# A change to a kernel

A Trainium2 kernel in raw Bass. Each change is traced through the code before it is run; then its result is given, and at the end why.

## The inputs

From the reference program:

~~~python
kernel_name = 'mk_decoder_postln_d2_seqx_r8_d26d7b'
~~~

The reference program's inputs, by name, type and shape:

~~~text
x: float32 [8, 256, 256]
ctx_2048: float32 [8, 64, 256]
L0_attn_in_proj_w: float32 [10272, 256]
L0_attn_conv_w: float32 [6144, 1, 4]
L0_attn_conv_b: float32 [6144]
L0_attn_dt_bias: float32 [32]
L0_attn_A_log: float32 [32]
L0_attn_D: float32 [32]
L0_attn_norm_w: float32 [4096]
L0_attn_out_proj_w: float32 [256, 4096]
L0_xattn_Wq: float32 [256, 256]
L0_xattn_bq: float32 [256]
L0_xattn_Wkv: float32 [256, 512]
L0_xattn_bkv: float32 [512]
L0_xattn_Wp: float32 [256, 256]
L0_xattn_bp: float32 [256]
L0_ffn_gate_w: float32 [704, 256]
L0_ffn_up_w: float32 [704, 256]
L0_ffn_down_w: float32 [256, 704]
L0_ffn_gate_s: float32 [704]
L0_ffn_up_s: float32 [704]
L0_ffn_down_s: float32 [256]
L1_attn_w_norm: float32 [256]
L1_attn_w_qkv: float32 [384, 256]
L1_attn_w_out: float32 [256, 256]
L1_xattn_Wq: float32 [256, 256]
L1_xattn_Wk: float32 [256, 256]
L1_xattn_Wv: float32 [256, 256]
L1_ffn_gate_w: float32 [64, 256]
L1_ffn_w_gate_up: float32 [64, 352, 256]
L1_ffn_w_down: float32 [64, 256, 176]
L1_ffn_ws_gate_up: float32 [704, 256]
L1_ffn_ws_down: float32 [256, 352]
~~~

## The kernel

This version passes the check below. Parts that the changes do not touch are left out, as marked.

~~~python
from contextlib import ExitStack
import numpy as np
import concourse.bass as bass
import concourse.mybir as mybir
F32 = mybir.dt.float32
BF16 = mybir.dt.bfloat16
ALU = mybir.AluOpType
ACT = mybir.ActivationFunctionType
AX = mybir.AxisListType
P = 128
E = 256
KE = E // P
B, S = 8, 256
# ... lines 14 to 18 left out
H, HP, N, G, CK = 32, 128, 128, 8, 4
I = H * HP
HG = H // G
# ... lines 22 to 25 left out
GH = G // 2
NP = B // 2
# ... lines 28 to 192 left out
def pair_turns(eng, slot, ahead):
# ... lines 194 to 196 left out
    def groups(g2, last):
        for at in range(B):
            slot([turn(g2, at + k, last) if not (last and at + k >= B) else None for k in range(ahead + 1)])
    for t in range(-ahead, 0):
        slot([Pair(0, t + k) if t + k >= 0 else None for k in range(ahead + 1)])
# ... lines 202 to 204 left out
def mamba_bc(nc, a, r, half, cb):
    with ExitStack() as ctx, ExitStack() as ctx2:
# ... lines 207 to 244 left out
        def _(pool):
# ... lines 246 to 251 left out
            def slot(s):
                pool.wait_ge(kept, LEAD + s[0].n + 1)
                for u in range(2):
                    pool.tensor_tensor(rows(s[0], u), rows(s[0], u), mask[:], ALU.mult)
            pair_turns(pool, slot, 0)
        @block.tensor
        def _(pe):
# ... lines 259 to 276 left out
            def slot(s):
                if s[2]:
                    project(s[2])
                if s[0]:
                    cross(s[0])
            pair_turns(pe, slot, AHEAD)
        @block.scalar
        def _(act):
# ... lines 285 to 293 left out
            def silu(s):
# ... lines 295 to 303 left out
            def slot(s):
                if s[2]:
                    tap(s[2])
                if s[0]:
                    keep(s[0])
                if s[1]:
                    silu(s[1])
            pair_turns(act, slot, AHEAD)
        @block.vector
        def _(dve):
            dve.drain().then_inc(convolved, LEAD)
            def slot(s):
                s = s[0]
                loads(dve, s)
                for c in range(BC):
                    dve.wait_ge(tapped, LEAD + s.n * BC + c + 1)
                    conv_taps(dve, pre[s.par][c], ps[s.par][c], par[s.pg][:, c, :], 0, None).then_inc(convolved, 1)
            pair_turns(dve, slot, 0)
# ... lines 322 to 327 left out
STEPS = [Step(n) for n in range(GH * NP)]
def head_slots(first, last, body):
    for k in range(first, len(STEPS) * HG + last):
        body(k)
def at_head(h):
    return (STEPS[h // HG], h % HG, h) if 0 <= h < len(STEPS) * HG else None
def mamba_heads(nc, a, r, half, cum_rows, dtc, cb):
    with ExitStack() as ctx, ExitStack() as ctx2:
# ... lines 336 to 346 left out
        w_in = [sb(f"w{i}", [P, KE, HG, XG, HP], F32) for i in range(2)]
        w_out = [sb(f"wo{i}", [P, HG, E]) for i in range(2)]
        par = [sb(f"par{i}", [P, HG, NPAR]) for i in range(2)]
        dskip = [sb(f"d{i}", [P, HG]) for i in range(2)]
        cumb = [sb(f"cumb{i}", [P, HG, 2, S]) for i in range(2)]
        sel = [sb(f"sel{i}", [P, TW, 2, HG]) for i in range(2)]
        less = [sb(f"less{i}", [P, TW, HG]) for i in range(2)]
        decay = [sb(f"decay{i}", [P, 2, TRI]) for i in range(HG)]
        pre = [sb(f"pre{i}", [P, 2, S]) for i in range(2)]
        xs = [sb(f"xs{i}", [P, 2 * S]) for i in range(HG)]
        gate = [sb(f"gate{i}", [P, 2 * S]) for i in range(HG)]
        halves = sb("halves", [P, HG])
# ... lines 359 to 363 left out
        hh = [sb(f"h{i}", [P, 2 * S]) for i in range(HG)]
        sq = [sb(f"sq{i}", [P, 2 * S]) for i in range(2)]
        sqs = [sb(f"sqs{i}", [P, 2 * S]) for i in range(2)]
        var = sb("var", [P, TW])
        rstd = sb("rstd", [P, TW])
        px = [psum(f"px{i}", [P, 2, S]) for i in range(2)]
        pz = psum("pz", [P, 2 * S])
        pxt = psum("pxt", [P, TW, HP])
        py = psum("py", [P, 2, S])
        po = [psum(f"po{i}", [P, TPB, E]) for i in range(2)]
        pss = psum("pss", [P, 512])
        loaded = [sem(f"loaded{i}") for i in range(2)]
        cums = [sem(f"cums{i}") for i in range(2)]
        scaled = sem("wout_scaled")
        picked = sem("picked")
        argued = sem("argued")
        decayed = sem("decayed")
        projected = sem("projected")
        gprojected = sem("gprojected")
        tapped = sem("tapped")
        gated = sem("gated")
        opened = sem("opened")
        tanhed = sem("tanhed")
        convolved = sem("convolved")
        silued = sem("silued")
        turned = sem("turned")
        weighed = sem("weighed")
        matched = sem("matched")
        scanned = sem("scanned")
        finished = sem("finished")
        squared = sem("squared")
        totalled = sem("totalled")
        pooled = sem("pooled")
        outed = sem("outed")
        vared = sem("vared")
        rooted = sem("rooted")
        added = sem("added")
        block = ctx2.enter_context(nc.Block())
        def slot(parts, k):
            for ahead, part in parts:
                if at_head(k + ahead):
                    part(*at_head(k + ahead))
        @block.sync
        def _(sp):
            def group(s):
                pg = s.pg
                after(sp, added, (s.g - 1) * NP)
                g = s.g * 2 + half
                sp.dma_start(w_in[pg][:], a["w_xg"][g]).then_inc(loaded[pg], 16)
                sp.dma_start(w_out[pg][:], a["w_out"][g]).then_inc(loaded[pg], 16)
                sp.dma_start(par[pg][:], a["h_par"][g]).then_inc(loaded[pg], 16)
                sp.dma_start(dskip[pg][:], a["d_skip"][g].partition_broadcast(P)).then_inc(loaded[pg], 16)
            def cum(s):
                after(sp, decayed, (s.n - 1) * HG)
                sp.dma_start(cumb[s.vb][:].rearrange("p j u l -> p j (u l)"),
                             cum_rows[bass.ds((s.g * 2 + half) * HG, HG), bass.ds(s.p * 2 * S, 2 * S)].partition_broadcast(P)).then_inc(cums[s.vb], 16)
            for s in STEPS:
                if s.p == 0:
                    group(s)
                cum(s)
            sp.wait_ge(added, len(STEPS))
        @block.gpsimd
        def _(pool):
            pool.memset(halves[:], 0.5)
            pool.drain()
            def group(s):
                pg = s.pg
                pool.wait_ge(loaded[pg], (s.g2 + 1) * 64)
                pool.tensor_tensor(dskip[pg][:], dskip[pg][:], halves[:], ALU.mult)
                pool.tensor_tensor(w_out[pg][:], w_out[pg][:], par[pg][:, :, CK + 1:CK + 2].to_broadcast([P, HG, E]),
                                   ALU.mult).then_inc(scaled, 1)
            def match(s, j, h):
                after(pool, scanned, h - 1)
                pool.wait_ge(decayed, h + 1)
                cbj = cb[:, s.p * GH + j, :, :]
                pool.tensor_tensor(mix[j % 2][:], decay[j][:], cbj, ALU.mult).then_inc(matched, 1)
            def total(s, j, h):
                if j:
                    pool.drain()
                    pool.wait_ge(squared, h + 1)
                    pool.tensor_tensor(sqs[s.vb][:], sqs[s.vb][:], sq[j % 2][:], ALU.add).then_inc(totalled, 1)
            def root(s):
                pool.wait_ge(vared, s.n + 1)
# ... lines 447 to 457 stand in the diff
        @block.tensor
        def _(pe):
            def project(s, j, h):
                if s.p == 0 and j == 0:
                    pe.wait_ge(loaded[s.pg], (s.g2 + 1) * 64)
                after(pe, convolved, h - 1)
                for k in range(KE):
                    mm = pe.matmul(px[j % 2][:].rearrange("p u l -> p (u l)"), w_in[s.pg][:, k, j, 0, :],
                                   r.xT[:, k, s.p * 2 * S:(s.p + 1) * 2 * S], start=(k == 0), stop=(k == KE - 1))
                mm.then_inc(projected, 1)
                after(pe, opened, h)
                for k in range(KE):
                    mm = pe.matmul(pz[:], w_in[s.pg][:, k, j, 1, :], r.xT[:, k, s.p * 2 * S:(s.p + 1) * 2 * S],
                                   start=(k == 0), stop=(k == KE - 1))
                mm.then_inc(gprojected, 1)
            def scan(s, j, h):
                pe.wait_ge(weighed, h + 1)
                pe.wait_ge(matched, h + 1)
                after(pe, finished, h)
                for u in range(2):
                    pe.matmul(py[:, u, :], xt[j % 2][:, u * TPB, :], mix[j % 2][:, u, 0:S], start=True, stop=False)
                    mm = pe.matmul(py[:, u, P:S], xt[j % 2][:, u * TPB + 1, :], mix[j % 2][:, u, S:TRI], start=False, stop=True)
                mm.then_inc(scanned, 1)
            def turn(s, j, h):
                pe.wait_ge(silued, h + 1)
                after(pe, weighed, h)
                for t in range(TW):
                    mm = pe.transpose(pxt[:, t, :], xs[j][:, t * P:(t + 1) * P], r.ident[:])
                mm.then_inc(turned, 1)
            def out(s, j, h):
                pe.wait_ge(finished, h + 1)
                if j == 0:
                    after(pe, added, s.n)
                    pe.wait_ge(scaled, s.g + 1)
                for t in range(TW):
                    mm = pe.matmul(po[t // TPB][:, t % TPB, :], hh[j][:, t * P:(t + 1) * P], w_out[s.pg][:, j, :],
                                   start=(j == 0 and t % TPB == 0), stop=(j == HG - 1), skip_group_check=True)
                mm.then_inc(outed, 1)
                if j == HG - 1:
                    pe.wait_ge(totalled, (s.n + 1) * (HG - 1))
                    after(pe, vared, s.n)
                    for t in range(TW):
                        mm = pe.matmul(pss[:, t:t + 1], sqs[s.vb][:, t * P:(t + 1) * P], r.ones[:, 0:1], start=True, stop=True)
                    mm.then_inc(pooled, 1)
            parts = ((3, project), (1, scan), (2, turn), (-1, out))
            head_slots(-3, 1, lambda k: slot(parts, k))
        @block.scalar
        def _(act):
            def decays(s, j, h):
                act.wait_ge(argued, h + 1)
                for u in range(2):
                    act.activation(decay[j][:, u, P:S], cumb[s.vb][:, j, u, P:S], ACT.Exp, bias=less[s.vb][:, u * TPB, j:j + 1])
                    for b in range(TPB):
                        own = decay[j][:, u, 2 * b * P:(2 * b + 1) * P]
                        ins = act.activation(own, own, ACT.Exp, bias=less[s.vb][:, u * TPB + b, j:j + 1])
                ins.then_inc(decayed, 1)
            def square(s, j, h):
                act.wait_ge(finished, h + 1)
                if j == 0:
                    after(act, pooled, s.n - 1)
                    act.activation(sqs[s.vb][:], hh[j][:], ACT.Square).then_inc(squared, 1)
                else:
                    after(act, totalled, s.n * (HG - 1) + (0, 0, -1, 1)[j])
                    act.activation(sq[j % 2][:], hh[j][:], ACT.Square).then_inc(squared, 1)
            def activate(s, j, h):
                if s.p == 0 and j == 0:
                    act.wait_ge(loaded[s.pg], (s.g2 + 1) * 64)
                act.wait_ge(projected, h + 1)
                after(act, silued, h - 1)
                act.activation(pre[j % 2][:], px[j % 2][:], ACT.Identity,
                               bias=par[s.pg][:, j, CK:CK + 1], scale=par[s.pg][:, j, CK - 1:CK]).then_inc(tapped, 1)
                act.wait_ge(gprojected, h + 1)
                after(act, opened, h - 1)
                act.activation(tz[j % 2][:], pz[:], ACT.Tanh, scale=0.5).then_inc(gated, 1)
            def weigh(s, j, h):
                after(act, scanned, h - 1)
                act.wait_ge(turned, h + 1)
                for t in range(TW):
                    ins = act.activation(xt[j % 2][:, t, :], pxt[:, t, :], ACT.Copy, scale=sel[s.vb][:, t, 0, j:j + 1])
                ins.then_inc(weighed, 1)
            def tanh(s, j, h):
                act.wait_ge(convolved, h + 1)
                act.activation(tx[j % 2][:], pre[j % 2][:].rearrange("p u l -> p (u l)"), ACT.Tanh, scale=0.5).then_inc(tanhed, 1)
            parts = ((2, decays), (0, square), (3, activate), (2, weigh), (3, tanh))
            head_slots(-3, 0, lambda k: slot(parts, k))
        @block.vector
        def _(dve):
            def select(s):
                at = (s.g * 2 + half) * HG
                rows = dtc[:, s.p * TW:(s.p + 1) * TW, :].rearrange("p t (c h) -> p t c h", c=2)[:, :, :, at:at + HG]
                dve.tensor_scalar(less[s.vb][:], rows[:, :, 1, :], -1.0, None, ALU.mult)
                ins = dve.tensor_copy(sel[s.vb][:], rows)
                ins.then_inc(picked, 1)
            def conv(s, j, h):
                if s.p == 0 and j == 0:
                    dve.wait_ge(loaded[s.pg], (s.g2 + 1) * 64)
                dve.wait_ge(tapped, h + 1)
                conv_taps(dve, pre[j % 2], px[j % 2], par[s.pg][:, j, :], 0, None).then_inc(convolved, 1)
            def open_(s, j, h):
                dve.wait_ge(gated, h + 1)
                dve.scalar_tensor_tensor(out=gate[j][:], in0=tz[j % 2][:], scalar=1.0, in1=pz[:],
                                         op0=ALU.add, op1=ALU.mult).then_inc(opened, 1)
            def silu(s, j, h):
                dve.wait_ge(tanhed, h + 1)
                dve.scalar_tensor_tensor(out=xs[j][:], in0=tx[j % 2][:], scalar=1.0, in1=pre[j % 2][:].rearrange("p u l -> p (u l)"),
                                         op0=ALU.add, op1=ALU.mult).then_inc(silued, 1)
            def argue(s, j, h):
                dve.wait_ge(cums[s.vb], (s.g * (NP // 2) + s.two + 1) * 16)
                after(dve, matched, h - HG + 1)
                own = decay[j][:].rearrange("p u (b l) -> p u b l", l=P)[:, :, 0:3:2, :]
                cum = cumb[s.vb][:, j, :, :].rearrange("p u (b l) -> p u b l", l=P)
                lim = sel[s.vb][:, :, 1, j].rearrange("p (u b) -> p u b", b=TPB)[:, :, :, None].to_broadcast([P, 2, TPB, P])
                dve.tensor_tensor(own, cum, lim, ALU.min).then_inc(argued, 1)
            def finish(s, j, h):
                if j == 0:
                    dve.wait_ge(scaled, s.g + 1)
                dve.wait_ge(scanned, h + 1)
                dve.scalar_tensor_tensor(out=y[:], in0=xs[j][:], scalar=dskip[s.pg][:, j:j + 1], in1=py[:].rearrange("p u l -> p (u l)"),
                                         op0=ALU.mult, op1=ALU.add)
                dve.drain()
                after(dve, outed, h - HG + 1)
                dve.tensor_tensor(hh[j][:], y[:], gate[j][:], ALU.mult).then_inc(finished, 1)
            def variance(s):
                dve.wait_ge(pooled, s.n + 1)
                after(dve, rooted, s.n)
                dve.tensor_scalar(var[:], pss[:, 0:TW], 1.0 / GS, 4 * MAMBA_EPS, ALU.mult, ALU.add).then_inc(vared, 1)
            def add(s):
                dve.wait_ge(rooted, s.n + 1)
                for t in range(TW):
                    row = r.x[:, s.p * TW + t, :]
                    ins = dve.scalar_tensor_tensor(out=row, in0=po[t // TPB][:, t % TPB, :], scalar=rstd[:, t:t + 1], in1=row,
                                                   op0=ALU.mult, op1=ALU.add)
# ... lines 590 to 604 stand in the diff
def norm_stage(nc, a, r, index, out=None):
    tag = f"norm{index}"
    U = 4
    with ExitStack() as ctx:
        def sb(name, shape, dt=F32):
            return ctx.enter_context(nc.sbuf_tensor(f"{tag}_{name}", shape, dt))
        stats = [sb(f"stats{i}", [P, U, 6]) for i in range(2)]
        mv = [sb(f"mv{i}", [P, U, 2]) for i in range(2)]
        rstd = [sb(f"rstd{i}", [P, U]) for i in range(2)]
        pt = [[ctx.enter_context(nc.psum_tensor(f"{tag}_pt{i}{k}", [P, U * P], F32)) for k in range(KE)] for i in range(2)]
        varied, rooted, normed, turned, kept, stored = r.norm_sems
        block = ctx.enter_context(nc.Block())
        TURNS = NT // U
        at = index * TURNS
        @block.vector
        def _(dve):
            def moments(t):
                for u in range(U):
                    dve.bn_stats(stats[t % 2][:, u, :], r.x[:, t * U + u, :])
                dve.drain()
                for u in range(U):
                    dve.bn_aggr(mv[t % 2][:, u, :], stats[t % 2][:, u, :])
                dve.drain()
                dve.tensor_scalar(mv[t % 2][:, :, 1:2], mv[t % 2][:, :, 1:2], LN_EPS, None, ALU.add).then_inc(varied, 1)
            moments(0)
            for t in range(TURNS):
                if t + 1 < TURNS:
                    moments(t + 1)
                dve.wait_ge(rooted, at + t + 1)
                for u in range(U):
                    ins = dve.tensor_scalar(r.x[:, t * U + u, :], r.x[:, t * U + u, :], mv[t % 2][:, u, 0:1], rstd[t % 2][:, u:u + 1],
                                            ALU.subtract, ALU.mult)
                ins.then_inc(normed, 1)
        @block.gpsimd
        def _(pool):
            forget(pool, r)
            for t in range(TURNS):
                pool.wait_ge(varied, at + t + 1)
                pool.tensor_tensor(rstd[t % 2][:], mv[t % 2][:, :, 1], r.mhalf[:, 0:U], ALU.pow).then_inc(rooted, 1)
        if out is not None:
            @block.sync
            def _(sp):
                for t in range(TURNS):
                    sp.wait_ge(normed, at + t + 1)
                    sp.dma_start(out.rearrange("(n p) e -> p n e", p=P)[:, t * U:(t + 1) * U, :], r.x[:, t * U:(t + 1) * U, :]).then_inc(stored, 16)
                sp.wait_ge(stored, TURNS * 16)
            return
        @block.tensor
        def _(pe):
            for t in range(TURNS):
                pe.wait_ge(normed, at + t + 1)
                pe.wait_ge(kept, LEAD + at + t - 1)
                for k in range(KE):
                    for u in range(U):
                        mm = pe.transpose(pt[t % 2][k][:, u * P:(u + 1) * P], r.x[:, t * U + u, k * P:(k + 1) * P], r.ident[:])
                mm.then_inc(turned, 1)
        @block.scalar
        def _(act):
            for t in range(TURNS):
                act.wait_ge(turned, at + t + 1)
                for k in range(KE):
                    ins = act.activation(r.xT[:, k, t * U * P:(t + 1) * U * P], pt[t % 2][k][:], ACT.Copy)
                ins.then_inc(kept, 1)
XH, XD = 16, E // 16
M = B * 64
KM = M // P
QS = 64
ROUND = 1.5 * 2.0 ** 23
LN255 = float(np.log(255.0))
def fake_quant_scales(dve, scale, inv, amax, factor, gain):
    dve.tensor_scalar(scale, amax, factor, 1e-8, ALU.mult, ALU.max)
    dve.drain()
    dve.reciprocal(inv, scale)
    dve.drain()
    if gain != 1.0:
        dve.tensor_scalar(inv, inv, gain, None, ALU.mult)
        dve.drain()
def xattn0_stage(nc, a, r):
    with ExitStack() as ctx:
        def sb(name, shape, dt=F32):
# ... lines 685 to 1224 left out
def attn1_tokens(nc, a, r, wqkv, wout, wscale):
    with ExitStack() as ctx:
# ... lines 1227 to 1335 left out
        def _(pool):
# ... lines 1337 to 1352 left out
            def root(s):
                pool.wait_ge(varied, s + 1)
                pool.tensor_tensor(rs[:], ss[:], r.mhalf[:, 0:TPB], ALU.pow).then_inc(rooted, 1)
# ... lines 1356 to 1364 left out
            for turn, m in slots():
                if (s := due(turn, m, VAR)) is not None:
                    root(s)
# ... lines 1368 to 1816 left out
def xattn1_queries(nc, a, r, keysT, vals, wq):
    with ExitStack() as ctx:
# ... lines 1819 to 1873 left out
        def _(pe):
# ... lines 1875 to 1921 left out
            def slot(cur, nxt, m):
                for ahead, part in ((2, score), (0, mix)):
                    if m + ahead >= 0 and item(cur, nxt, m + ahead):
                        part(*item(cur, nxt, m + ahead))
            def body(prev, cur, nxt):
                for m in range(NI):
# ... lines 1928 to 1932 left out
                    slot(cur, nxt, m)
# ... lines 1934 to 1941 left out
            for m in range(-2, 0):
                slot(first, None, m)
# ... lines 1944 to 1946 left out
        def _(act):
# ... lines 1948 to 1964 left out
            def root(s):
                act.wait_ge(squared, LEAD + s.b + 1)
                act.activation(rs[:], ss[:], ACT.Sqrt).then_inc(rooted, 1)
# ... lines 1968 to 1974 left out
            def body(prev, cur, nxt):
                for m in range(NI):
# ... lines 1977 to 1983 left out
                    if nxt and m == ROOT:
                        root(nxt)
# ... lines 1986 to 1989 left out
            root(first)
# ... lines 1991 to 2183 left out
        before = sb("before", [P, P], BF16)
# ... lines 2185 to 2275 left out
def experts_stage(nc, a, r, aug, slots, ends, rounds, expert, held):
# ... lines 2277 to 2279 left out
    with ExitStack() as ctx:
# ... lines 2281 to 2458 left out
        def _(act):
# ... lines 2460 to 2476 left out
            def silu(j, n):
# ... lines 2478 to 2484 left out
            def body(past, g, i):
                j = g * RING + i
                silu(j, i % 2)
# ... lines 2488 to 2562 left out
def layouts(i):
# ... lines 2564 to 2571 left out
    conv = np.concatenate([i["L0_attn_conv_w"][:, 0, :], i["L0_attn_conv_b"][:, None],
                           padded(i["L0_attn_norm_w"], (I + 2 * G * N,))[:, None]], 1)
    o["bc_par"] = conv[I:].reshape(2, G, P, NPAR).transpose(1, 2, 0, 3)
    o["h_par"] = conv[:I].reshape(G, HG, P, NPAR).transpose(0, 2, 1, 3)
    o["w_xg"] = np.stack([wx.reshape(G, HG, HP, KE, P), gate.reshape(G, HG, HP, KE, P)], 2).transpose(0, 5, 4, 1, 2, 3)
    o["w_out"] = i["L0_attn_out_proj_w"].T.reshape(G, HG, P, E).transpose(0, 2, 1, 3)
    o["d_skip"] = i["L0_attn_D"].reshape(G, HG)
# ... lines 2579 to 2616 left out
~~~

## The check

Each version is built for the chip and then run in the instruction-level simulator with its race detector on. The run must end, and the outputs must be finite and agree with the reference within bounds. A version can fail by a data race, a semaphore race, a deadlock, NaN or inf, wrong values, a read of memory that it has not written, or a refusal by the build. The simulator fills memory that was never written with NaN and refuses most reads of bytes that still belong to an earlier tile. The race detector takes semaphore waits and drains, with what follows from them, as order. Queue order serves between TensorE's matmuls and transposes, except in the row-tile case below; on another engine it does not order a compute instruction's write after an earlier compute instruction's read, whatever the distance. It also counts as data races, when nothing orders them, two engines on one PSUM bank and 32-partition quadrant, reads included; two matmuls from different row tiles of one tiling mode into one bank and quadrant; and two Pool instructions in which different Q7 cores both read or both write the same 16 partitions, the cores being counted from each operand's start partition. A wait on an engine's compute instruction covers its earlier compute instructions. Most reads of SBUF or PSUM bytes last written under another tensor's name are refused, padding included.

## Change 1, to the kernel above

~~~diff
--- before.py
+++ after.py
@@ -447,11 +447,11 @@
                 after(pool, added, s.n)
                 pool.tensor_tensor(rstd[:], var[:], r.mhalf[:, 0:TW], ALU.pow).then_inc(rooted, 1)
             def body(k):
+                if k % HG == 1 and k > HG:
+                    root(STEPS[k // HG - 1])
+                slot(((2, match), (-1, total)), k)
                 if k % (HG * NP) == HG * NP // 2 and k // HG + NP // 2 < len(STEPS):
                     group(STEPS[k // HG + NP // 2])
-                slot(((2, match), (-1, total)), k)
-                if k % HG == 1 and k > HG:
-                    root(STEPS[k // HG - 1])
             group(STEPS[0])
             head_slots(-2, 1, body)
             root(STEPS[-1])
@@ -590,15 +590,17 @@
                 ins.then_inc(added, 1)
             def body(k):
                 n, j = divmod(k, HG)
-                slot(((0, finish), (2, silu)), k)
                 if j == 0 and n + 1 < len(STEPS):
                     select(STEPS[n + 1])
+                slot(((0, finish),), k)
                 if j == 1 and n >= 1:
                     variance(STEPS[n - 1])
-                slot(((3, conv), (3, open_), (3, argue)), k)
+                slot(((2, silu), (3, argue)), k)
                 if j == 1 and n >= 1:
                     add(STEPS[n - 1])
+                slot(((3, conv), (3, open_)), k)
             select(STEPS[0])
+            dve.drain()
             head_slots(-3, 0, body)
             variance(STEPS[-1])
             add(STEPS[-1])
~~~

### Trace

1. Hunks in order.
 - Pool `body`: `root` moves ahead of `match`/`total`, and `group` moves behind them. It touches `rstd`, `var`, `dskip`, `w_out`, `rooted`, `scaled`.
 - Vector `body`: `select` moves ahead of `finish` (`sel`, `less`); `silu` goes behind `variance`; `argue` goes ahead of `conv`/`open_`; `add` goes ahead of `conv`/`open_`.
 - A `dve.drain()` follows `select(STEPS[0])`.

2. Sizes: HG=4, NP=4, GH=4, 16 steps, 64 heads. Vector runs k=-3..63, Pool -2..64, PE -3..64, ScalarE -3..63.

3. Does `select(n+1)` at k=4n overwrite `sel`/`less` of step n-1 while ScalarE reads them? Head 4n-1 is the last reader, in `weigh` and `decays`. `finish(4n)` with its wait for scanned 4n+1 no longer precedes it. `finish(4n-1)` still does, and waits scanned >= 4n. `scan(4n-1)` waits `weighed, h + 1` = 4n and `matched, h + 1` = 4n; `match(4n-1)` waits `decayed, h + 1` = 4n. Both reads are ordered. The Vector engine's own reader, `argue(4n-1)`, ran at k=4n-4, with later `finish` drains between.

4. Is `sel` visible to `argue`? The Trainium skill's VectorE page warns that the pipeline flush does not make a same-engine read-after-write safe. At k=-3 `argue(0)` is now the first instruction, but the new `dve.drain()` follows `select(STEPS[0])`. Later, `select(n+1)` at 4n is followed by `finish(4n)` with `dve.drain()`, and the first reader is `argue(4n+4)` at 4n+1. Negative k never has j==0, so no select repeats. ScalarE reads `less` and `sel` behind `argued`, which covers the earlier select.

5. Does Pool deadlock with `root(n-1)` first at k=4n+1? It needs vared n from `variance` at Vector k=4n+1, behind `finish(4n+1)`. That needs `scan(4n+1)` (PE k=4n), hence `match(4n+1)` (Pool k=4n-1). `variance` needs pooled n from PE k=4n: `turn(4n+2)` there needs `silu(4n+2)`, Vector k=4n; totalled 3n needs `total(4n-1)`, Pool k=4n. Nothing in this chain uses `match(4n+3)`, which now sits behind root. `added` >= n-1 was reached at k=4n-3. No cycle.

6. Vector k=4n+1 with `add` before `conv(4n+4)`: `silu(4n+3)` needs `tanh(4n+3)` from ScalarE k=4n, fed by `conv(4n+3)` at Vector k=4n. `argue(4n+4)` needs matched 4n+1, from `match(4n)`, and `cum(n+1)`, gated on decayed 4n. `add` needs only `root`. ScalarE `activate(4n+4)` follows `square(4n+1)`, which needs totalled 3n, already reached. PE `out(4n)` waits added n and is freed sooner. First trip k=5: `root(STEPS[0])`, variance 0, add 0. Last k=61 handles step 14; the tail handles 15. Closed.

7. Pool `group` at k=16g+8 waits the loads of group g+1; sync issues those after added 4g, reached at Vector k=16g+1, with its earlier `cum(4g+3)` gated on decayed 16g+8, from ScalarE k=16g+5. Their use begins at head 16g+16. Placing it after `slot` costs nothing.

8. Data hazards of the reordered Vector pieces.
 - `open_` at k writes the `gate` read by `finish(k-1)`: the drain in `finish(k)` lies between.
 - `y`: `scan(k)` waits finished k before `finish(k)` may write.
 - `silu(h)` writes `xs[j]`: `finish(h-4)` read it before its own drain, and `turn(h-4)` precedes scanned.
 - `pre`: `activate` waits silued h-1; `silu` reads after tanhed, behind convolved.
 - `argue` writes `decay[j]` after matched h-3.
 - `rstd` and `var` are guarded by `added` and `rooted`.

9. PSUM: `add` reads `po` while `out(4n)` is held on added n. `pss` is held by `vared`, `px` by `convolved`, `pz` by `opened`, `py` by `finished`. No pair is freed by the moves.

10. Pool's own pairs: `total` keeps `pool.drain()`; `mix[j % 2]` is held by scanned h-1; `rstd` is disjoint from `sqs` and `w_out`. The full-tile operands start at partition 0, so the Q7 split agrees.

11. `conv_taps` is left out; the orders above do not rest on drains inside it. The riskiest change is the early `select` overwriting `sel`, closed by `dve.wait_ge(scanned, h + 1)` in `finish(4n-1)`; next is the first `argue`, closed by the new drain. The forecast is a pass.

Verdict before the run: it passes the check (chance of passing: 90 in 100).

### Result

The version passed the check. It also gave the right result on a Trainium2 chip.

## Why change 1 passed

A near version failed with a data race:

~~~text
RaceCondition: Single-core race (core 0)
READ(h0_sel0) without proper synchronization with prior op WRITE(h0_sel0) which is DVE instruction #119, but this READ is only synchronized with DVE instructions through #117.
Prior Instruction I-4633 : DVE TensorCopy out=[dt.float32@h0_sel0_set:[[32, 128], [1, 32]]] in=[dt.float32@dtc_set:[[1024, 128], [32, 8], [1, 4]]]  update:S[h0_picked]++1
Current Instruction I-4635 : DVE TensorTensor wait:S[h0_cums0]>=16 out=[dt.float32@h0_decay0_set:[[768, 128], [384, 2], [256, 2], [1, 128]]] in=[dt.float32@h0_cumb0_set:[[2048, 128], [1, 512]], dt.float32@h0_sel0_set+4:[[32, 128], [8, 4], [0, 128]]] op=AluOpType.min  update:S[h0_argued]++1
~~~

From that version to this one:

~~~diff
--- before.py
+++ after.py
@@ -601,4 +601,5 @@
                 slot(((3, conv), (3, open_)), k)
             select(STEPS[0])
+            dve.drain()
             head_slots(-3, 0, body)
             variance(STEPS[-1])
~~~

The place most easily broken is the first `argue`. The change puts `(3, argue)` ahead of `(3, conv), (3, open_)`, and at k=-3 neither `finish` nor `silu` has a head. So `argue(0)` directly follows `select(STEPS[0])` and reads the `sel` that `tensor_copy` has just written. Its waits do not order this: `cums` counts a DMA, and the `matched` wait asks for nothing yet. The added `dve.drain()` does.

The near version lacks that drain. Its message names the pair: the TensorCopy into `h0_sel0`, DVE #119, and the TensorTensor min waiting on `h0_cums0`, synchronized only through #117. The rule is in the message, and the Trainium skill's VectorE page says likewise that queue order and the pipeline flush do not make a same-engine read-after-write safe.

Before the change `conv(0)` and `open_(0)` came between. What ordered the pair there is likely inside `conv_taps`, whose body is left out.

Later selects need no new drain: `select(n+1)` at k=4n precedes the `dve.drain()` in `finish(4n)`, and `argue(4n+4)` reads at k=4n+1. The early overwrite of the other buffer is held by `finish(4n-1)` waiting scanned 4n, behind weighed and matched 4n.

The trace in hindsight. The forecast was right. Step 4 decided it: it found that `argue(0)` became the first instruction after the select and that the new drain orders it; the near run confirms that need. Recounted: `finish(4n-1)` waits scanned 4n; `root(n-1)` needs vared n, pooled n and totalled 3n; group g+1 loads after added 4g. The pass settles the doubts over deadlock in steps 5 and 6 and over the early `select` in step 3, for the simulator; the result also reports a right chip run. Step 11 set `conv_taps` aside as left out and rested nothing on it.

To carry over. When a reordering on the Vector engine moves a reader up against the instruction that writes its operand, check the loop's first trip, where guarded pieces are absent, for a drain or wait that covers that write; later trips may be covered by a drain that the first lacks.
